# A change to a kernel

A Trainium2 kernel in Tile. Each change is traced through the code before it is run; then its result is given, and at the end why.

## The inputs

From the reference program:

~~~python
kernel_name = 'mk_adj_resnorm_d4_adj_512_a36b6e'
~~~

The reference program's inputs, by name, type and shape:

~~~text
x: float32 [2708, 512]
adj: float32 [2708, 2708]
L1_gnn_W_sa: float32 [512, 512]
L1_gnn_a_sa: float32 [1, 1024]
L1_gnn_W_gcnb: float32 [512, 512]
L1_gnn_b_gcnb: float32 [512]
L1_gnn_Wa: float32 [1, 1024]
L1_gnn_ba: float32 [1]
L1_gnn_Wb: float32 [1, 1024]
L1_gnn_bb: float32 [1]
L2_gnn_weight: float32 [4, 512, 512]
L3_gnn_W: float32 [512, 512]
L3_gnn_b: float32 [512]
~~~

## The kernel

This version passes the check below. Parts that the changes do not touch are left out, as marked.

~~~python
from contextlib import ExitStack
import concourse.bass as bass
import concourse.tile as tile
from concourse import mybir
from concourse._compat import with_exitstack
from concourse.masks import make_identity
F32 = mybir.dt.float32
BF = mybir.dt.bfloat16
AF = mybir.ActivationFunctionType
ALU = mybir.AluOpType
P = 128
EPS = 1e-5
NH = 1354
KT = 11
RANGES = [(0, 384), (384, 384), (768, 256), (1024, 330)]
RANGES0 = [(768, 256), (0, 384), (384, 384), (1024, 330)]
PLAIN = dict(P1=0, P7=1, P5=2, P6=3, P4=4, P3=5, P2=6)
FIRST = [("11", "B11", "a"), ("12", "B21", "a"), ("11", "B12", "b"), ("12", "B22", "b"),
# ... lines 19 to 29 stand in the diff
    nc = tc.nc
    N, D = x.shape
    NT = 2 * KT
    DC = D // P
    HD = D // 2
    assert N == 2 * NH and D == 512
    const = ctx.enter_context(tc.tile_pool(name="const", bufs=1))
    feat = ctx.enter_context(tc.tile_pool(name="feat", bufs=1))
    pool = ctx.enter_context(tc.tile_pool(name="pool", bufs=1))
    small = ctx.enter_context(tc.tile_pool(name="small", bufs=6))
    psum = ctx.enter_context(tc.tile_pool(name="psum", bufs=1, space=bass.MemoryType.PSUM))
    dram = ctx.enter_context(tc.tile_pool(name="dram", bufs=1, space=bass.MemoryType.DRAM))
    ident = const.tile([P, P], F32, name="ident")
# ... lines 43 to 54 left out
    gate = const.tile([P, NT, 2], F32, name="gate")
    rcol = const.tile([P, NT, 2], F32, name="rcol")
    rdeg = const.tile([P, NT], F32, name="rdeg")
    wab_sb = const.tile([P, 2 * DC, 2], F32, name="wab_sb")
# ... lines 59 to 73 stand in the diff
        return pool.tile([P, 384], F32, name=nm, tag="ring", bufs=RING)
    def tmp(nm):
        return pool.tile([P, 384], F32, name=nm, tag="tmp", bufs=NTMP)
    def trans(nm):
        return pool.tile([P, 384], F32, name=nm, tag="ring", bufs=RING)
    def nat(nm):
        return pool.tile([P, D], F32, name=nm, tag="nat", bufs=6)
    def mask_tile():
        return pool.tile([P, 384], BF, name="mask", tag="mask", bufs=6)
    def bank(nm, shape=None):
        return psum.tile(shape or [P, D], F32, name=nm, tag="x", bufs=8)
    events = []
# ... lines 86 to 136 stand in the diff
        q = x_source(src, k)[("B11", "B12", "B21", "B22").index(s)]
        t = b12_tile(k) if s == "B12" else new_x(s, k)
        eng.dma_start(out=t[:w], in_=q)
    def next_x(base, src, sums=0.95, halves=-0.25):
        q = nc.gpsimd
        for k in range(KT):
            f = k / KT
            if (k * P) < RANGES[-1][0]:
# ... lines 145 to 148 left out
                at(base - 0.85 + f, lambda k=k: x_load(src, k, "B21", q))
                at(base + 0.1 + f, lambda k=k: x_last(k))
            else:
                at(base + halves + 0.05 * (k - 8), lambda k=k: x_load(src, k, "B22", q))
# ... lines 153 to 173 stand in the diff
            pb = base + 7 * r - plain
            ph = PLAIN
            ks = range(nk)
            def load(ij, k, R0=R0, n=n, r=r, plain=plain):
                hi, hj = int(ij[0]) - 1, int(ij[1]) - 1
                w = wt(k)
# ... lines 180 to 196 stand in the diff
            def comb(dst, a, b, op, k, n=n, r=r, R0=R0):
                w = wt(k)
# ... lines 199 to 204 stand in the diff
            cw = {"s3": 0.3, "s1": 1.25, "s2": 2.1, "s4": 4.3}
            pw = {ij: (p + 0.3, f) for ij, (p, f) in when.items()}
            if plain:
                when = {"11": (-4.0, 0.2), "12": (-3.8, 0.2), "21": (-2.4, 0.4), "22": (-1.6, 0.4)}
                pw = {"11": (-0.9, 0.6), "12": (-0.3, 0.6), "21": (3.3, 0.9), "22": (4.1, 0.9)}
# ... lines 210 to 217 stand in the diff
                f = 0.75 * k / nk
                at(pb + cw["s3"] + f, lambda k=k, comb=comb: comb("s3", "11", "21", ALU.subtract, k))
                at(pb + cw["s1"] + f, lambda k=k, comb=comb: comb("21", "21", "22", ALU.add, k))
                at(pb + cw["s2"] + f, lambda k=k, comb=comb: comb("11", "21", "11", ALU.subtract, k))
                at(pb + cw["s4"] + f, lambda k=k, comb=comb: comb("11", "12", "11", ALU.subtract, k))
            B = {}
            def step(p, k, k0, k1, B=B, n=n, r=r):
                home, start = {"P1": ("u", 1), "P6": ("u", 0), "P7": ("c", 1), "P4": ("c", 0), "P5": ("d", 1),
                               "P3": ("d", 0), "P2": ("a", 1)}[p]
                w = wt(k)
                for c in range(2):
                    if k == k0 and start:
                        B[home, c] = bank("acc" + home)
                    nc.tensor.matmul(B[home, c][:, :n], X[STAT[p], k][:w, c * P : (c + 1) * P],
                                     A[r, MOV[p], k][:w, :n], start=bool(start and k == k0), stop=k == k1,
                                     skip_group_check=True)
            def plain_step(i, k, B=B, n=n, r=r):
                ij, st, home = FIRST[i]
# ... lines 236 to 241 left out
            if plain:
                for i in range(8):
                    for k in ks:
                        at(pb + i + k / nk, lambda i=i, k=k, step=plain_step: step(i, k))
            for p, i in ph.items() if not plain else ():
# ... lines 247 to 253 stand in the diff
                    at(pb + pos[k], lambda p=p, k=k, step=step, o=order: step(p, k, o[0], o[-1]))
            T = {}
            C = {}
# ... lines 257 to 260 left out
            def add(nm, t, other, h, e, T=T, B=B, C=C, n=n):
                for c in range(2):
                    o = B[other, c] if len(other) == 1 else T[other, c]
                    d = T[t, c] if nm == t else tmp(nm)
                    nc.vector.tensor_tensor(d[:, :n], T[t, c][:, :n], o[:, :n], ALU.add)
                    T[nm, c] = d
                    if h is not None:
                        C[h, 2 * e + c] = d
# ... lines 269 to 293 left out
    def layernorm(dsts, y, w, on_scalar=False):
        st = small.tile([P, 6], F32, name="st")
# ... lines 296 to 303 left out
        for d, c0, c1 in dsts:
# ... lines 305 to 308 left out
    def targets(t, direct, nm):
        if direct:
            k = t % KT
            return [(new_x("B11", k), 0, HD), (b12_tile(k), HD, D)]
        o = nat(nm)
        return [(o, 0, D)]
    def store(dst, dsts, w):
        for d, c0, c1 in dsts:
            nc.gpsimd.dma_start(out=dst[:, c0:c1], in_=d[:w])
    def cols(dsts, c):
        for d, c0, c1 in dsts:
            if c0 <= c * P < c1:
                return d[:, c * P - c0 : (c + 1) * P - c0]
    def untranspose(C, h, lo, w):
        ps = bank("ps_n")
        for c in range(DC):
            nc.tensor.transpose(ps[:w, c * P : (c + 1) * P], C[h, c][:, lo : lo + w], ident)
        return ps
    def transposed(dsts, w):
        ps = bank("ps_t", [P, DC, P])
        for c in range(DC):
            nc.tensor.transpose(ps[:, c, :w], cols(dsts, c)[:w], ident[:w, :w])
        t = pool.tile([P, DC, P], F32, name="xT", tag="xT", bufs=2)
        nc.scalar.copy(t[:, :, :w], ps[:, :, :w])
        return t
# ... lines 334 to 347 stand in the diff
    V = {}
    def tiles_of(R0, n):
# ... lines 350 to 356 stand in the diff
    def count_mask(R0, n, h, i, t=None, on_vector=False):
        w = wt(i % KT)
        t = cnt.pop((R0, h, i)) if t is None else t
# ... lines 360 to 374 left out
    def count_row(R0, n, h):
        ts = tiles_of(R0, n)
        r = small.tile([P, 2, 4], F32, name="r", bufs=2)
        ps = cnt.pop(h)
# ... lines 379 to 385 left out
    def spread_row(R0, n, h):
        r = cnt.pop((R0, h))
        pr = bank("pr")
        for j, q in enumerate(tiles_of(R0, n)):
# ... lines 390 to 400 stand in the diff
    def prep0(r, R0, n, h, hj, k, a):
        w = wt(k)
        t = trans("s")
        nc.vector.scalar_tensor_tensor(t[:w, :n], a[:w, :n], 0.0, row[R0, h][:w, :n], ALU.is_gt, ALU.mult)
        nc.vector.tensor_tensor(a[:w, :n], a[:w, :n], t[:w, :n], ALU.add)
    def run_sums(R0, n, h, after, quarters=True):
        ps = bank("rs", [P, 4])
# ... lines 408 to 411 left out
        ts = list(range(R0 // P, (R0 + n + P - 1) // P))
# ... lines 413 to 444 left out
    def done0(p0, dp, last, R0, n, h, C, tiles):
        for i, (t, lo, w) in enumerate(tiles):
            got = {}
            def a(t=t, got=got):
                got["x"] = fetch(X0[t])
            def b(t=t, lo=lo, w=w, got=got):
                ps = untranspose(C, h, lo, w)
                y = got["x"]
                nc.vector.scalar_tensor_tensor(y[:w], ps[:w], rd[t][:w], y[:w], ALU.mult, ALU.add)
                o = targets(t, last and not h, "o")
                layernorm(o, y, w, not last)
                store(X1[t], o, w)
            p = p0 + dp * i
# ... lines 458 to 464 stand in the diff
        for n in range(2):
            v = nat("va")
            nc.scalar.dma_start(out=v, in_=bcast(a_sa[:, n * D : (n + 1) * D], D))
            for c in range(DC):
                nc.vector.scalar_tensor_tensor(y, ws[c], 1.0, v, ALU.mult, ALU.mult,
# ... lines 470 to 484 stand in the diff
    for k in range(KT):
        f = k / KT
        at(-5.0 + f, lambda k=k: x0_load(k, "B11"))
        at(-4.5 + 0.3 * f, lambda k=k: x0_load(k, "B21"))
        at(-4.0 + 0.3 * f, lambda k=k: x0_load(k, "B12"))
        at(-3.0 + 0.3 * f, lambda k=k: x0_load(k, "B22"))
# ... lines 491 to 517 stand in the diff
            nc.vector.tensor_scalar(gate_x[:, q, j], sc[:, q, 2 + j], bab_sb[:, j : j + 1], None, ALU.add)
        s01 = small.tile([P, 4], F32, name="s01", bufs=2)
        nc.vector.tensor_scalar(s01[:, :m], sc[:, q, 0], 0.01, None, ALU.mult)
# ... lines 521 to 527 left out
    got1 = {}
    i = 0
    for R0, n in RANGES:
        for h in (1, 0):
# ... lines 532 to 541 stand in the diff
            h = int(ij[0]) - 1
# ... lines 543 to 549 stand in the diff
                nc.vector.scalar_tensor_tensor(d[:w, :n], a[:w, :n], 0.0, d[:w, :n], ALU.not_equal, ALU.add)
        for ij, p in (("11", -0.6), ("21", 0.05), ("22", 1.05), ("12", 3.6)):
            for k in range(KT):
                at(pb + p + 0.8 * k / KT, lambda ij=ij, k=k: tally(ij, k))
        def end(h):
            d = deg.pop((R0, h))
            ps = bank("ds", [P, 4])
            for i, q in enumerate(ts):
                wq = wt(q)
                nc.tensor.matmul(ps[:wq, i : i + 1], d[:, q * P - R0 : q * P - R0 + wq], ones_f, start=True, stop=True)
            for i, q in enumerate(ts):
                wq = wt(q)
# ... lines 562 to 568 stand in the diff
        for i, (t, lo, w) in enumerate(tiles):
            def b(t=t, lo=lo, w=w):
                pz = bank("pz", [P, 2])
                for c in range(DC):
                    nc.tensor.matmul(pz[:w], C[h, c][:, lo : lo + w], wab_sb[:, c, :], start=c == 0,
                                     stop=c == DC - 1)
                nc.vector.tensor_tensor(gate[:w, t, :], pz[:w], gate_x[:w, t, :], ALU.add)
                nc.scalar.activation(gate[:w, t, :], gate[:w, t, :], AF.Sigmoid)
                px = dense(lambda c: C[h, c][:, lo : lo + w], W[1], w)
                y = nat("y")
                nc.vector.tensor_tensor(y[:w], px[:w], vec[1][:w], ALU.add)
# ... lines 580 to 594 stand in the diff
        t = hj * KT + k
        e, f = trans("e"), trans("f")
        nc.scalar.activation(e[:w, :n], row[R0, h][0][:w, :n], AF.Exp, bias=neg_s[:w, t : t + 1])
        nc.scalar.activation(f[:w, :n], row[R0, h][1][:w, :n], AF.Exp, bias=neg_s01[:w, t : t + 1])
        nc.vector.tensor_tensor(e[:w, :n], e[:w, :n], f[:w, :n], ALU.min)
# ... lines 600 to 606 stand in the diff
            nc.vector.tensor_tensor(o, s, eps_col[:w, t : t + 1], ALU.add)
            nc.vector.reciprocal(o, o)
            nc.vector.tensor_tensor(o, o, gate[:w, t, 0:1], ALU.mult)
# ... lines 610 to 613 left out
    def done2(p0, dp, last, R0, n, h, C, tiles):
        gots = []
        for i, (t, lo, w) in enumerate(tiles):
            got = {}
            gots.append(got)
            def a(t=t, got=got):
                got["xb"] = fetch(XB[t])
            def b(t=t, lo=lo, w=w, got=got):
                px = dense(lambda c: C[h, c][:, lo : lo + w], W[2], w)
                y = got["xb"]
                nc.vector.scalar_tensor_tensor(y[:w], px[:w], rd[t][:w], y[:w], ALU.mult, ALU.add)
            def c(t=t, w=w, got=got):
                nc.scalar.activation(got["xb"][:w], got["xb"][:w], AF.Sigmoid)
            def d(t=t, w=w, got=got):
                got["x1"] = fetch(X1[t])
                y = got["x1"]
                nc.vector.tensor_tensor(y[:w], y[:w], got["xb"][:w], ALU.add)
                layernorm([(y, 0, D)], y, w)
# ... lines 632 to 645 stand in the diff
            q = p0 + g * m + 0.02 + 0.04 * i
            at(p - 0.3, a)
            at(p, b)
            at(q, c)
            at(q + 0.1, d)
# ... lines 651 to 729 stand in the diff
        if p < START:
            strict = len(nc.cur_bb.bb.instructions)
    last = {}
    for n, i in enumerate(list(nc.cur_bb.bb.instructions)[:3 * strict]):
        if i.engine in last:
            tc.add_manual_dep(i, last[i.engine].name,
# ... lines 736 to 739 left out
def kernel(x, adj, L1_gnn_W_sa, L1_gnn_a_sa, L1_gnn_W_gcnb, L1_gnn_b_gcnb, L1_gnn_Wa, L1_gnn_ba, L1_gnn_Wb,
# ... lines 741 to 761 left out
    for name, a in host.items():
        a = np.ascontiguousarray(a)
        arrays[f"in_{name}"] = a
        args.append(nc.dram_tensor(f"in_{name}", a.shape, mybir.dt.from_np(a.dtype), kind="ExternalInput").ap())
    args.append(nc.dram_tensor("out_0", host["x"].shape, F32, kind="ExternalOutput").ap())
# ... lines 767 to 770 left out
~~~

## The check

Each version is built for the chip and then run in the instruction-level simulator with its race detector on. The run must end, and the outputs must be finite and agree with the reference within bounds. A version can fail by a data race, a semaphore race, a deadlock, NaN or inf, wrong values, a read of memory that it has not written, or a refusal by the build. The simulator fills memory that was never written with NaN and refuses most reads of bytes that still belong to an earlier tile. Tile gives a tile its slot at its first write; tiles of one tag take their slots in the order in which the code first writes them, while other ready work may be reordered; a deadlock over slots is found when the kernel is built.

## Change 1, to the kernel above

~~~diff
--- before.py
+++ after.py
@@ -19,11 +19,18 @@
          ("21", "B11", "c"), ("22", "B21", "c"), ("21", "B12", "d"), ("22", "B22", "d")]
 STAT = dict(P1="B11", P7="T3", P5="T1", P6="T2", P2="B21", P4="T4", P3="B22")
 MOV = dict(P1="11", P7="s3", P5="21", P6="11", P2="12", P4="22", P3="11")
-RING = 42
+RING = 38
+NTMP = 17
+RANGES2 = [(0, 338), (676, 339)]
+ORDER2 = [["Q3", "Q2", "Q1", "Q6", "Q5", "Q7", "Q4"], ["Q1", "Q6", "Q7", "Q5", "Q4", "Q3", "Q2"]]
+OPS2 = dict(Q1=("11", "B11"), Q2=("12", "B21"), Q3=("s4", "B22"), Q4=("22", "T4"), Q5=("s1", "T1"),
+            Q6=("s2", "T2"), Q7=("s3", "T3"))
+K2 = 5
+SETS = ["B11", "B21", "B22", "T1", "T2", "T3", "T4"]
 START = 5.0
-NTMP = 9
 def wt(k):
     return min(P, NH - k * P) if k < KT else P
+HOME = [("A", 0), ("A", 1), ("A", 2), ("B", 0), ("B", 1), ("C", 0), ("C", 1), ("C", 2), ("D", 0), ("D", 1), ("R", 0)]
 @with_exitstack
 def gnn_kernel(ctx: ExitStack, tc: tile.TileContext, x, adjT, w_sa, a_sa, w_gcn, b_gcn, wab, bab, w_hop, w_out,
                b_out, out):
@@ -59,15 +66,24 @@
     bab_sb = const.tile([P, 2], F32, name="bab_sb")
     vmat = const.tile([P, DC, 4], F32, name="vmat")
     sc = const.tile([P, NT, 4], F32, name="sc")
-    nc.vector.memset(sc, 0.0)
+    sc2 = const.tile([P, NT, 2, 4], F32, name="sc2")
+    nc.vector.memset(sc2, 0.0)
     def feature(nm):
         return [dram.tile([wt(t % KT), D], F32, name=f"{nm}{t}", tag=f"{nm}{t}") for t in range(NT)]
     X1, XB, X2, Y0, Y1, Y2, X3 = (feature(nm) for nm in ("X1_", "XB_", "X2_", "Y0_", "Y1_", "Y2_", "X3_"))
     X0 = [x[h * NH + k * P : h * NH + k * P + wt(k), :] for h in range(2) for k in range(KT)]
     OUT = [out[h * NH + k * P : h * NH + k * P + wt(k), :] for h in range(2) for k in range(KT)]
-    X2T, X3T, SROW, DROW = ({(R0, h): dram.tile([c, w], F32, name=f"{nm}{R0}_{h}", tag=f"{nm}{R0}_{h}")
-                             for R0, w in RANGES for h in range(2)}
-                            for nm, c in (("X2T", D), ("X3T", D), ("SR", 2), ("DR", 1)))
+    SROW = {(R0, h): dram.tile([2, w], F32, name=f"SR{R0}_{h}", tag=f"SR{R0}_{h}")
+            for R0, w in RANGES for h in range(2)}
+    DROW = [dram.tile([1, NH], F32, name=f"DR{h}", tag=f"DR{h}") for h in range(2)]
+    X2T = {(g, h): dram.tile([D, 2 * n], F32, name=f"X2T{g}_{h}", tag=f"X2T{g}_{h}")
+           for g, (_, n) in enumerate(RANGES2) for h in range(2)}
+    X3T = {(g, h, s): dram.tile([D, n], F32, name=f"X3T{g}_{h}{s}", tag=f"X3T{g}_{h}{s}")
+           for g, (_, n) in enumerate(RANGES2) for h in range(2) for s in range(2)}
+    SUMS = ("s1", "s2", "s3", "s4")
+    SD = {m: dram.tile([NH, NH], F32, name=f"A{m}", tag=f"A{m}") for m in SUMS}
+    SE = {(m, g, s): dram.tile([HD, n], F32, name=f"E{m}{g}{s}", tag=f"E{m}{g}{s}")
+          for m in SUMS for g, (_, n) in enumerate(RANGES2) for s in range(2)}
     def bcast(src, n):
         return bass.AP(tensor=src.tensor, offset=src.offset, ap=[[0, P], [1, n]])
     def ring_tile(nm):
@@ -86,51 +102,46 @@
     def at(pos, fn):
         events.append((pos, len(events), fn))
     X = {}
-    def feat_tile(s, k):
-        if k < KT:
-            return feat.tile([P, HD], F32, name=f"{s}_{k}", tag=f"{s}_{k}")
-        return feat.tile([P, HD], F32, name=f"{s}_{k}", tag=f"e{k}_0")
-    EXT = {"T3": (1, 0), "T1": (1, 1), "T2": (2, 0), "B21": (2, 1), "T4": (3, 0), "B22": (3, 1)}
-    ext = {}
-    def ext_tile(s, k):
-        if s == "B11":
-            return feat.tile([P, HD], F32, name=f"eB{k}", tag=f"eB{k}")
-        i, half = EXT[s]
-        if (k, i) not in ext:
-            ext[k, i] = feat.tile([P, D], F32, name=f"e{k}_{i}", tag=f"e{k}_{i}")
-        return ext[k, i][:, half * HD : (half + 1) * HD]
-    def load_w(src, k):
+    groups = {}
+    def group(s, g):
+        shape = [P, HD] if g == "R" else [P, 3, HD]
+        groups[s, g] = (feat.tile(shape, F32, name=f"{s}{g}", tag=f"{s}{g}"), set())
+    def new_x(s, k):
+        X[s, k] = place(s, *HOME[k])
+        return X[s, k]
+    def place(s, g, i):
+        if (s, g) not in groups or i in groups[s, g][1]:
+            group(s, g)
+        t, used = groups[s, g]
+        used.add(i)
+        return t if g == "R" else t[:, i, :]
+    def spare_part(s, g):
+        return groups[s, g][0][:, 2, :]
+    def load_w(src):
         ts = []
         for c in range(DC):
-            t = feat.tile([P, D], F32, name=f"w{k}_{c}", tag=f"e{k}_{c}")
+            t = feat.tile([P, D], F32, name=f"w_{c}", tag=f"w_{c}")
             nc.scalar.dma_start(out=t, in_=src[c * P : (c + 1) * P, :])
             ts.append(t)
         return ts
-    def new_x(s, k):
-        X[s, k] = feat_tile(s, k) if k < KT else ext_tile(s, k)
-        return X[s, k]
     b12 = {}
     def x_sums(k):
         w = wt(k)
         b = b12.pop(k)
         b11, b22 = X["B11", k], X["B22", k]
-        for d, i, j in (("T1", b, b11), ("T2", b22, "T1"), ("T3", b22, b)):
-            j = X[j, k] if isinstance(j, str) else j
-            o = b if d == "T3" and ("B12", k) in X else new_x(d, k)
-            nc.vector.tensor_tensor(o[:w], i[:w], j[:w], ALU.subtract)
+        nc.vector.tensor_tensor(new_x("T1", k)[:w], b[:w], b11[:w], ALU.subtract)
+        nc.vector.tensor_tensor(new_x("T2", k)[:w], b22[:w], X["T1", k][:w], ALU.subtract)
+        X["T3", k] = b
+        nc.vector.tensor_tensor(b[:w], b22[:w], b[:w], ALU.subtract)
         X.pop(("B12", k), None)
     def x_last(k):
         w = wt(k)
         nc.vector.tensor_tensor(new_x("T4", k)[:w], X["B21", k][:w], X["T2", k][:w], ALU.subtract)
     def b12_tile(k):
-        b12[k] = pool.tile([P, HD], F32, name="b12", tag="b12", bufs=4)
+        b12[k] = place("T3", *HOME[k])
         return b12[k]
     def x_source(src, k):
-        if k < KT:
-            lo, hi = src[k], src[KT + k]
-        else:
-            e = (k - KT) * P
-            lo, hi = src[0][e : e + P, :], src[0][HD + e : HD + e + P, :]
+        lo, hi = src[k], src[KT + k]
         return lo[:, :HD], lo[:, HD:], hi[:, :HD], hi[:, HD:]
     def x_load(src, k, s, eng):
         w = wt(k)
@@ -153,21 +164,45 @@
                 at(base + max(halves, 0.1) + 0.05 * (k - 8), lambda k=k: x_load(src, k, "B21", q))
                 at(base + sums + 0.03 * (k - 8), lambda k=k: x_sums(k))
                 at(base + sums + 0.4 + 0.03 * (k - 8), lambda k=k: x_last(k))
-    def next_ext(base, src):
-        for k in (KT, KT + 1):
-            def go(k=k):
-                ext.clear() if k == KT else None
-                for s in ("B11",):
-                    x_load([src], k, s, nc.scalar)
-            at(base + 0.2, go)
-            def rest(k=k):
-                for s in ("B22", "B12", "B21"):
-                    x_load([src], k, s, nc.scalar)
-                x_sums(k)
-                x_last(k)
-            at(base + 1.05 + 0.2 * (k - KT), rest)
-    def sweep(base, nk, ranges, prep=None, extra=None, done=None, evac=None, ext_src=None, lead=0.0, first=False,
-              late=None, sums=False):
+    def next_x2(base, src, ext_src=None, one=False):
+        q = nc.gpsimd
+        m = RANGES2[1][0] // P
+        early = {"B11": (-5.8, m), "B12": (-4.8, m)}
+        if one:
+            early["B22"] = (-0.95, RANGES[-1][0] // P)
+        def go(s, ks, ext):
+            for k in ks:
+                x_load(src, k, s, q)
+            if ext and ext_src is not None:
+                c0 = HD if s in ("B12", "B22") else 0
+                for i, g in enumerate("BD"):
+                    r0 = (HD if s in ("B21", "B22") else 0) + i * P
+                    h = "T3" if s == "B12" else s
+                    if g == "D" and ks[-1] < 8:
+                        group(h, g)
+                    nc.scalar.dma_start(out=groups[h, g][0][:, 2, :], in_=ext_src[r0 : r0 + P, c0 : c0 + HD])
+        for s, p in (("B22", 0.0 if one else -1.95), ("B21", 0.02), ("B11", 1.6), ("B12", 1.8)):
+            ks = list(range(KT))
+            if s in early:
+                lo, m = early[s]
+                at(base + lo, lambda s=s, m=m: go(s, range(m), True))
+                ks = range(m, KT)
+            at(base + p, lambda s=s, ks=ks: go(s, ks, ks[0] == 0))
+        def sums(g):
+            i = slice(0, 2 if g in "BD" and ext_src is None else 3)
+            part = lambda t: t[: wt(KT - 1)] if g == "R" else t[:, i, :]
+            for s in ("T1", "T2", "T4"):
+                group(s, g)
+            t = {s: part(groups[s, g][0]) for s in SETS}
+            nc.vector.tensor_tensor(t["T1"], t["T3"], t["B11"], ALU.subtract)
+            nc.vector.tensor_tensor(t["T2"], t["B22"], t["T1"], ALU.subtract)
+            nc.vector.tensor_tensor(t["T3"], t["B22"], t["T3"], ALU.subtract)
+            nc.vector.tensor_tensor(t["T4"], t["B21"], t["T2"], ALU.subtract)
+            for s in ("T1", "T2", "T3", "T4"):
+                groups[s, g][1].update(range(3))
+        for i, g in enumerate("ACBDR"):
+            at(base + 3.2 + 0.5 * i, lambda g=g: sums(g))
+    def sweep(base, nk, ranges, prep=None, extra=None, done=None, first=False, late=None, sums=False, save=False):
         A, spare = {}, {}
         for r, (R0, n) in enumerate(ranges):
             plain = first and r == 0
@@ -180,17 +215,12 @@
                 if plain and ij == "22" and k >= KT - 8:
                     i = k - (KT - 8)
                     if i % 2 == 0:
-                        spare[i // 2] = feat.tile([P, D], F32, name="aw", tag=f"e{KT + 1}_{i // 2}")
+                        spare[i // 2] = feat.tile([P, D], F32, name="aw", tag=f"w_{i // 2}")
                     t = spare[i // 2][:, i % 2 * HD : i % 2 * HD + n]
                 else:
                     t = ring_tile("a" + ij)
-                if k < KT:
-                    j0 = hj * NH + k * P
-                    src = adjT[j0 : j0 + w, hi * NH + R0 : hi * NH + R0 + n]
-                else:
-                    e = hj * HD + (k - KT) * P
-                    src = ext_src[R0, hi][e : e + P, :]
-                nc.sync.dma_start(out=t[:w, :n], in_=src)
+                j0 = hj * NH + k * P
+                nc.sync.dma_start(out=t[:w, :n], in_=adjT[j0 : j0 + w, hi * NH + R0 : hi * NH + R0 + n])
                 A[r, ij, k] = t
             def prepare(ij, k, r=r, R0=R0, n=n):
                 prep(r, R0, n, int(ij[0]) - 1, int(ij[1]) - 1, k, A[r, ij, k])
@@ -199,6 +229,9 @@
                 if dst == "s3":
                     A[r, "s3", k] = ring_tile("s3")
                 nc.vector.tensor_tensor(A[r, dst, k][:w, :n], A[r, a, k][:w, :n], A[r, b, k][:w, :n], op)
+                if save:
+                    m = dst if dst == "s3" else {("21", "21"): "s1", ("11", "21"): "s2", ("11", "12"): "s4"}[dst, a]
+                    nc.gpsimd.dma_start(out=SD[m][k * P : k * P + w, R0 : R0 + n], in_=A[r, dst, k][:w, :n])
                 if sums and (dst, a) in (("21", "21"), ("11", "12")):
                     add_run(R0, int(dst == "21"), n, w, A[r, dst, k])
             when = {"11": (-1.0, 1.0), "21": (-0.4, 1.0), "22": (0.75, 0.8), "12": (3.2, 1.0)}
@@ -210,8 +243,8 @@
             for ij in ("11", "21", "22", "12"):
                 for k in ks:
                     p, f = when[ij]
-                    at(pb + p - lead + f * k / nk, lambda ij=ij, k=k, load=load: load(ij, k))
-                    if prep is not None and k < KT:
+                    at(pb + p + f * k / nk, lambda ij=ij, k=k, load=load: load(ij, k))
+                    if prep is not None:
                         p, f = pw[ij]
                         at(pb + p + f * k / nk, lambda ij=ij, k=k, prepare=prepare: prepare(ij, k))
             for k in ks if not plain else ():
@@ -247,7 +280,7 @@
                 order = list(ks)
                 pos = {k: i + k / nk for k in ks}
                 if p == "P1" and r == 0 and late is not None:
-                    order = [k for k in ks if not 8 <= k < KT] + [8, 9, 10]
+                    order = list(range(8)) + [8, 9, 10]
                     pos.update({k: i + j / nk for j, k in enumerate(order)})
                     pos.update({k: i + late + 0.05 * (k - 8) for k in (8, 9, 10)})
                 for k in ks:
@@ -334,14 +367,17 @@
     def dense(lhs, wts, w):
         ps = bank("ps_d")
         for c in range(DC):
-            nc.tensor.matmul(ps[:w], lhs(c), wts[c], start=c == 0, stop=c == DC - 1)
+            for n in range(len(wts) // DC):
+                r = wts[c] if len(wts) == DC else wts[2 * c + n]
+                o = ps[:w] if len(wts) == DC else ps[:w, n * HD : (n + 1) * HD]
+                nc.tensor.matmul(o, lhs(c), r, start=c == 0 and n == 0, stop=c == DC - 1, skip_group_check=True)
         return ps
     def fetch(src, nm="ld"):
         t = nat(nm)
         nc.sync.dma_start(out=t[: src.shape[0]], in_=src)
         return t
-    def store_T(dst, xT, lo, w):
-        nc.gpsimd.dma_start(out=dst[:, lo : lo + w].rearrange("(c p) i -> p c i", p=P), in_=xT[:, :, :w])
+    def store_T(dst, xT):
+        nc.gpsimd.dma_start(out=dst.rearrange("(c p) i -> p c i", p=P), in_=xT)
     S = [28.0 * s for s in range(8)]
     row, run, rd = {}, {}, {}
     cnt = {}
@@ -350,7 +386,7 @@
         return list(range(R0 // P, (R0 + n + P - 1) // P))
     def count_load(R0, n, h, i):
         w = wt(i % KT)
-        t = pool.tile([P, 384], F32, name="cl", tag="cl", bufs=4)
+        t = tmp("cl")
         j0 = (i // KT) * NH + (i % KT) * P
         nc.gpsimd.dma_start(out=t[:w, :n], in_=adjT[j0 : j0 + w, h * NH + R0 : h * NH + R0 + n])
         cnt[R0, h, i] = t
@@ -390,11 +426,11 @@
             w = wt(q)
             nc.tensor.transpose(pr[:, q * P - R0 : q * P - R0 + w], r[:w, 1, j : j + 1].to_broadcast([w, P]),
                                 ident[:w, :w])
-        row[R0, h] = ring_tile("row")
+        row[R0, h] = tmp("row")
         nc.scalar.copy(row[R0, h][:, :n], pr[:, :n])
     def add_run(R0, h, n, w, t):
         if (R0, h) not in run:
-            run[R0, h] = ring_tile("run")
+            run[R0, h] = tmp("run")
             nc.vector.tensor_copy(run[R0, h][:, :n], t[:, :n])
         else:
             nc.vector.tensor_tensor(run[R0, h][:w, :n], run[R0, h][:w, :n], t[:w, :n], ALU.add)
@@ -458,7 +494,7 @@
             at(p - 0.3, a)
             at(p, b)
     def start0():
-        ws = load_w(w_sa, KT)
+        ws = load_w(w_sa)
         nc.scalar.dma_start(out=wab_sb, in_=wab)
         nc.scalar.dma_start(out=bab_sb, in_=bcast(bab, 2))
         y = nat("vy")
@@ -470,15 +506,9 @@
                                                accum_out=vmat[:, c, n : n + 1])
         for c in range(DC):
             nc.vector.tensor_copy(vmat[:, c, 2:4], wab_sb[:, DC + c, :])
-    def spread_v(j):
-        ps = bank("pv")
-        for c in range(DC):
-            nc.tensor.transpose(ps[:, c * P : (c + 1) * P], vmat[:, c, j : j + 1].to_broadcast([P, P]), ident)
-        V[j] = feat.tile([P, D], F32, name=f"V{j}", tag=f"e{KT + 1}_{j}")
-        nc.scalar.copy(V[j], ps)
     def x0_load(k, s):
         if s == "B12":
-            X["B12", k] = b12[k] = X["T3", k] = feat_tile("T3", k)
+            X["B12", k] = b12_tile(k)
             nc.sync.dma_start(out=b12[k][: wt(k)], in_=x_source(X0, k)[1])
         else:
             x_load(X0, k, s, nc.scalar if s == "B11" else nc.sync)
@@ -491,27 +521,37 @@
         at(6.2 + 0.9 * f, lambda k=k: x_sums(k))
         at(7.5 + f, lambda k=k: x_last(k))
     at(9.3, start0)
-    for j in range(4):
-        at(11.2 + 0.4 * j, lambda j=j: spread_v(j))
     sweep(S[0], KT, RANGES0, prep=prep0, extra=extra0, done=done0, first=True, sums=True)
     next_x(S[1], X1)
     W = {}
     vec = {}
     def start1():
-        W[1] = load_w(w_gcn, KT)
+        W[1] = load_w(w_gcn)
         vec[1] = const.tile([P, D], F32, name="vec", tag="vec")
         nc.scalar.dma_start(out=vec[1], in_=bcast(b_gcn, D))
     at(S[1] - 1.0, start1)
     deg = {}
+    def spread_v():
+        homes = [spare_part(s, "B") for s in SETS] + [spare_part("B22", "D")]
+        for j in range(4):
+            ps = bank("pv")
+            for c in range(DC):
+                nc.tensor.transpose(ps[:, c * P : (c + 1) * P], vmat[:, c, j : j + 1].to_broadcast([P, P]), ident)
+            for e in range(2):
+                V[j, e] = homes[2 * j + e]
+                nc.scalar.copy(V[j, e], ps[:, e * HD : (e + 1) * HD])
+    at(S[1] + 0.5, spread_v)
     def score(t, w, got):
         x1 = got[t]
         junk = nat("vy")
         for j in range(4):
-            nc.vector.scalar_tensor_tensor(junk[:w], x1[:w], 1.0, V[j][:w], ALU.mult, ALU.mult,
-                                           accum_out=sc[:w, t, j : j + 1])
+            for e in range(2):
+                nc.vector.scalar_tensor_tensor(junk[:w, :HD], x1[:w, e * HD : (e + 1) * HD], 1.0, V[j, e][:w],
+                                               ALU.mult, ALU.mult, accum_out=sc2[:w, t, e, j : j + 1])
     def scores_end(R0, h, ts):
         q = slice(h * KT + ts[0], h * KT + ts[-1] + 1)
         m = len(ts)
+        nc.vector.tensor_tensor(sc[:, q, :], sc2[:, q, 0, :], sc2[:, q, 1, :], ALU.add)
         nc.vector.tensor_scalar(neg_s[:, q], sc[:, q, 1], -1.0, None, ALU.mult)
         nc.vector.tensor_scalar(neg_s01[:, q], sc[:, q, 1], -0.01, None, ALU.mult)
         for j in range(2):
@@ -532,10 +572,10 @@
             for k in tiles_of(R0, n):
                 def go(t=h * KT + k):
                     got1[t] = fetch(X1[t])
-                at(S[1] + 0.2 + i, go)
-                at(S[1] + 0.6 + i, lambda t=h * KT + k, w=wt(k): score(t, w, got1))
+                at(S[1] + 0.7 + 0.95 * i, go)
+                at(S[1] + 1.1 + 0.95 * i, lambda t=h * KT + k, w=wt(k): score(t, w, got1))
                 i += 1
-            at(S[1] + 0.62 + i - 1, lambda R0=R0, h=h, ts=tiles_of(R0, n): scores_end(R0, h, ts))
+            at(S[1] + 1.12 + 0.95 * (i - 1), lambda R0=R0, h=h, ts=tiles_of(R0, n): scores_end(R0, h, ts))
     def extra1(pb, r, R0, n, A):
         ts = tiles_of(R0, n)
         def tally(ij, k):
@@ -543,7 +583,7 @@
             w = wt(k)
             a = A[r, ij, k]
             if (R0, h) not in deg:
-                deg[R0, h] = d = ring_tile("deg")
+                deg[R0, h] = d = tmp("deg")
                 nc.vector.tensor_scalar(d[:w, :n], a[:w, :n], 0.0, None, ALU.not_equal)
             else:
                 d = deg[R0, h]
@@ -562,7 +602,7 @@
                 o = rdeg[:wq, h * KT + q : h * KT + q + 1]
                 nc.vector.tensor_scalar(o, ps[:wq, i : i + 1], 1.0, None, ALU.max)
                 nc.vector.reciprocal(o, o)
-                nc.gpsimd.dma_start(out=DROW[R0, h][0:1, q * P - R0 : q * P - R0 + wq].rearrange("a i -> i a"), in_=o)
+                nc.gpsimd.dma_start(out=DROW[h][0:1, q * P : q * P + wq].rearrange("a i -> i a"), in_=o)
         at(pb + 2.6, lambda: end(1))
         at(pb + 5.2, lambda: end(0))
     def done1(p0, dp, last, R0, n, h, C, tiles):
@@ -580,15 +620,17 @@
                 nc.scalar.mul(y[:w], y[:w], gate[:w, t, 1:2])
                 nc.gpsimd.dma_start(out=XB[t], in_=y[:w])
             at(p0 + dp * i, b)
-    sweep(S[1], KT, RANGES, extra=extra1, done=done1, late=0.85)
+    sweep(S[1], KT, RANGES, extra=extra1, done=done1, late=0.85, save=True)
     eps_col = const.tile([P, NT], F32, name="eps_col")
     def start2():
-        W[2] = load_w(w_sa, KT + 1)
         nc.scalar.activation(eps_col, g_col, AF.Exp)
         nc.vector.tensor_scalar(eps_col, eps_col, 1e-5, None, ALU.mult)
     at(S[2] - 1.9, start2)
     def start2b():
-        W[3] = load_w(w_hop[3], KT)
+        W[3] = load_w(w_hop[3])
+        W[2] = [spare_part(s, g) for s in ("T1", "T2", "T3", "T4") for g in "BD"]
+        for i, t in enumerate(W[2]):
+            nc.scalar.dma_start(out=t, in_=w_sa[i // 2 * P : (i // 2 + 1) * P, i % 2 * HD : (i % 2 + 1) * HD])
     at(S[2] + 2.5, start2b)
     def prep2(r, R0, n, h, hj, k, a):
         w = wt(k)
@@ -600,7 +642,7 @@
         nc.vector.scalar_tensor_tensor(a[:w, :n], a[:w, :n], 0.0, e[:w, :n], ALU.not_equal, ALU.mult)
     def extra2(pb, r, R0, n, A):
         def rows(h):
-            row[R0, h] = [ring_tile("row") for _ in range(2)]
+            row[R0, h] = [tmp("row") for _ in range(2)]
             for m in range(2):
                 nc.sync.dma_start(out=row[R0, h][m][:, :n], in_=bcast(SROW[R0, h][m : m + 1, :], n))
         def share(o, s, t, w):
@@ -632,14 +674,16 @@
                 nc.gpsimd.dma_start(out=X2[t], in_=y[:w])
             def e(lo=lo, w=w, got=got):
                 xT = transposed([(got["x1"], 0, D)], w)
-                store_T(X2T[R0, h], xT, lo, w)
+                for g, (i0, m) in enumerate(RANGES2):
+                    c0, c1 = max(R0 + lo, i0), min(R0 + lo + w, i0 + 2 * m)
+                    if c0 < c1:
+                        store_T(X2T[g, h][:, c0 - i0 : c1 - i0], xT[:, :, c0 - R0 - lo : c1 - R0 - lo])
                 got["xT"] = xT
             def f(t=t, w=w, got=got):
                 ps = dense(lambda c: got["xT"][:, c, :w], W[3], w)
-                o = targets(t, last and not h, "y0")
-                for tl, c0, c1 in o:
-                    nc.scalar.copy(tl[:w], ps[:w, c0:c1])
-                store(Y0[t], o, w)
+                o = nat("y0")
+                nc.scalar.copy(o[:w], ps[:w])
+                nc.gpsimd.dma_start(out=Y0[t], in_=o[:w])
             m = len(tiles)
             g = min(dp, 0.28)
             p = p0 + g * i
@@ -651,79 +695,226 @@
             at(q + 0.32 + 0.6 * dp * i, e)
             at(q + 0.5 + 0.6 * dp * i, f)
     sweep(S[2], KT, RANGES, prep=prep2, extra=extra2, done=done2, sums=True)
+    def split(h, r0, w):
+        out = []
+        r = r0
+        while r < r0 + w:
+            k = r // P
+            m = min(r0 + w, (k + 1) * P) - r
+            out.append((h * KT + k, r - k * P, r - r0, m))
+            r += m
+        return out
+    def store2(dst, o, h, r0, w):
+        for t, a, b, m in split(h, r0, w):
+            nc.gpsimd.dma_start(out=dst[t][a : a + m, :], in_=o[b : b + m, :])
+    def fetch2(src, h, r0, w):
+        o = nat("ld")
+        for t, a, b, m in split(h, r0, w):
+            nc.sync.dma_start(out=o[b : b + m, :], in_=src[t][a : a + m, :])
+        return o
+    def ext_sums(g):
+        n = RANGES2[g][1]
+        for s in range(2):
+            for q in range(2):
+                E = {}
+                for ij in ("11", "21", "22", "12"):
+                    E[ij] = ring_tile("a" + ij)
+                    e = (int(ij[1]) - 1) * HD + q * P
+                    nc.sync.dma_start(out=E[ij][:, :n], in_=X2T[g, int(ij[0]) - 1][e : e + P, s * n : (s + 1) * n])
+                E["s3"] = ring_tile("s3")
+                for m, o, a, b, op in (("s3", "s3", "11", "21", ALU.subtract), ("s1", "21", "21", "22", ALU.add),
+                                       ("s2", "11", "21", "11", ALU.subtract), ("s4", "12", "12", "11", ALU.subtract)):
+                    nc.vector.tensor_tensor(E[o][:, :n], E[a][:, :n], E[b][:, :n], op)
+                    nc.gpsimd.dma_start(out=SE[m, g, s][q * P : (q + 1) * P, :], in_=E[o][:, :n])
+    def sweep2(base, ext, done, extra=None):
+        nk = K2 + ext
+        u = 2 / 7
+        for g, (i0, n) in enumerate(RANGES2):
+            Q, C = {}, {}
+            for j, m in enumerate(ORDER2[g]):
+                b = base + 14 * g + 2 * j
+                op, st = OPS2[m]
+                Z, T, B = {}, {}, {}
+                def load(p, q, k, op=op, Z=Z, g=g, i0=i0, n=n):
+                    Z[p, q, k] = t = ring_tile("z")
+                    hi, hj = (None, None) if op[0] == "s" else (int(op[0]) - 1, int(op[1]) - 1)
+                    w = wt(KT - 1) if q == 2 else P
+                    if k < K2:
+                        r0, c0 = (q * K2 + k) * P, i0 + p * n
+                        src = SD[op] if hi is None else adjT[hj * NH : (hj + 1) * NH, hi * NH : (hi + 1) * NH]
+                        src = src[r0 : r0 + w, c0 : c0 + n]
+                    elif hi is None:
+                        src = SE[op, g, p][q * P : (q + 1) * P, :]
+                    else:
+                        src = X2T[g, hi][hj * HD + q * P : hj * HD + (q + 1) * P, p * n : (p + 1) * n]
+                    nc.sync.dma_start(out=t[:w, :n], in_=src)
+                for p, q, pos, f in ((0, 0, -3.0, 1.0), (1, 0, -2.5, 1.0), (1, 1, -1.3, 0.9), (0, 1, 1.6, 0.9)):
+                    for k in range(nk):
+                        at(b + u * (pos + f * k / nk), lambda p=p, q=q, k=k, f=load: f(p, q, k))
+                for p in (1, 0):
+                    at(b + u * (2.6 - 0.1 * p), lambda p=p, f=load: f(p, 2, 0))
+                def comb(o, x, y, op, k, Z=Z, n=n):
+                    if o == "s3":
+                        Z["s3", k] = ring_tile("s3")
+                    d = Z["s3", k] if o == "s3" else Z[o + (k,)]
+                    nc.vector.tensor_tensor(d[:, :n], Z[x + (k,)][:, :n], Z[y + (k,)][:, :n], op)
+                for o, x, y, op_, pos in (("s3", (0, 0), (1, 0), ALU.subtract, -0.5), ((1, 0), (1, 0), (1, 1), ALU.add, 0.6),
+                                          ((0, 0), (1, 0), (0, 0), ALU.subtract, 1.5),
+                                          ((0, 0), (0, 1), (0, 0), ALU.subtract, 4.05)):
+                    for k in range(nk):
+                        at(b + u * (pos + 0.8 * k / nk), lambda a=(o, x, y, op_, k), f=comb: f(*a))
+                def tsum(nm, x, y, T=T, st=st, nk=nk):
+                    for i in range(2):
+                        kk = min(3, nk - 3 * i)
+                        def get(v):
+                            if v[0] == "t":
+                                return T[v, i].rearrange("p (k d) -> p k d", d=P)[:, :kk, :]
+                            t = groups[st, "ABCD"[2 * (int(v[1]) - 1) + i]][0]
+                            c = int(v[2]) - 1
+                            return t[:, :kk, c * P : (c + 1) * P]
+                        T[nm, i] = ring_tile("t")
+                        nc.vector.tensor_tensor(get(nm), get(x), get(y), ALU.subtract)
+                for nm, x, y, pos in (("t3", "b22", "b12", -0.9), ("t1", "b12", "b11", 0.1), ("t2", "b22", "t1", 0.9),
+                                      ("t4", "b21", "t2", 1.9)):
+                    if g == j == 0:
+                        pos = max(pos, 0.4)
+                    at(b + u * pos, lambda a=(nm, x, y), f=tsum: f(*a))
+                def stat(v, k, T=T, st=st):
+                    i, kk = k // 3, k % 3
+                    if v[0] == "t":
+                        return T[v, i][:, kk * P : (kk + 1) * P]
+                    c = int(v[2]) - 1
+                    return groups[st, "ABCD"[2 * (int(v[1]) - 1) + i]][0][:, kk, c * P : (c + 1) * P]
+                def step(i, v, z, home, start, k, B=B, Z=Z, stat=stat, n=n, nk=nk):
+                    if start and k == 0:
+                        B[home] = bank("acc" + home)
+                    a = Z["s3", k] if z == "s3" else Z[z + (k,)]
+                    nc.tensor.matmul(B[home][:, :n], stat(v, k), a[:, :n], start=bool(start and k == 0),
+                                     stop=k == nk - 1, skip_group_check=True)
+                def rest(home, p, c, B=B, Z=Z, st=st, n=n):
+                    w = wt(KT - 1)
+                    nc.tensor.matmul(B[home][:, :n], groups[st, "R"][0][:w, c * P : (c + 1) * P], Z[p, 2, 0][:w, :n],
+                                     start=False, stop=True, skip_group_check=True)
+                for i, (v, z, home, start) in enumerate((
+                        ("b11", (0, 0), "u", 1), ("t3", "s3", "c", 1), ("t1", (1, 0), "d", 1), ("t2", (0, 0), "u", 0),
+                        ("t4", (1, 1), "c", 0), ("b22", (0, 0), "d", 0), ("b21", (0, 1), "a", 1))):
+                    for k in range(nk):
+                        at(b + u * (i + k / nk), lambda a=(i, v, z, home, start, k), f=step: f(*a))
+                for home, p, c, pos in (("c", 1, 0, 4.5), ("u", 1, 1, 4.7), ("d", 0, 1, 5.5), ("a", 0, 0, 6.5)):
+                    at(b + u * pos, lambda a=(home, p, c), f=rest: f(*a))
+                src, dst = {(0, "Q6"): ("Q1", "Q1"), (0, "Q4"): ("Q1", "Q1"), (1, "Q6"): ("Q1", "U"), (1, "Q7"): ("U", "V"),
+                            (1, "Q4"): ("V", "V"), (1, "Q3"): ("U", "U"), (1, "Q2"): ("Q1", "Q1")}.get((g, m), (None, m))
+                def leave(p, c, home, first, B=B, Q=Q, src=src, dst=dst, n=n):
+                    if not first:
+                        s_, d = Q[dst, p, c], Q[dst, p, c]
+                    elif src is None:
+                        Q[dst, p, c] = tmp("q")
+                        nc.scalar.copy(Q[dst, p, c][:, :n], B[home][:, :n])
+                        return
+                    else:
+                        s_ = Q[src, p, c]
+                        d = s_ if dst == src else tmp("q")
+                        Q[dst, p, c] = d
+                    nc.vector.tensor_tensor(d[:, :n], s_[:, :n], B[home][:, :n], ALU.add)
+                for p, c, home, first, pos in ((0, 0, "u", 1, 1.02), (1, 1, "c", 1, 2.02), (1, 1, "d", 0, 3.02),
+                                               (1, 0, "u", 1, 4.02), (0, 1, "u", 1, 4.03), (1, 1, "u", 0, 4.9),
+                                               (1, 0, "c", 0, 5.02), (0, 1, "d", 0, 6.02), (0, 0, "a", 0, 7.02)):
+                    at(b + u * pos, lambda a=(p, c, home, first), f=leave: f(*a))
+                after = {(0, "Q1"): [("Q2", "Q1")], (0, "Q5"): [("Q5", "Q1"), ("Q3", "Q5")],
+                         (0, "Q7"): [("Q5", "Q7"), ("Q1", "Q7")],
+                         (1, "Q5"): [("U", "Q5"), ("Q5", "V")]}.get((g, m), [])
+                def add(x, y, p, c, Q=Q, n=n):
+                    nc.vector.tensor_tensor(Q[x, p, c][:, :n], Q[x, p, c][:, :n], Q[y, p, c][:, :n], ALU.add)
+                for p, c, pos in ((1, 1, 5.1), (1, 0, 5.2), (0, 1, 6.2), (0, 0, 7.1)):
+                    for i, (x, y) in enumerate(after):
+                        at(b + u * (pos + 0.05 * i), lambda a=(x, y, p, c), f=add: f(*a))
+                fin = {(0, "Q5"): (0, "Q2", "Q3"), (0, "Q4"): (1, "Q1", "Q5"), (1, "Q4"): (1, "V", "Q5"),
+                       (1, "Q2"): (0, "Q1", "U")}.get((g, m))
+                if fin is not None:
+                    h, lo_, hi_ = fin
+                    def cc(s, c, Q=Q, lo_=lo_, hi_=hi_):
+                        return Q[hi_ if c >= 2 else lo_, s, c % 2]
+                    tiles = [(s, lo, min(P, n - lo)) for s in range(2) for lo in range(0, n, P)]
+                    done(b + 2.1, 0.15 if (g, h) != (1, 0) else 0.12, g, i0, n, h, cc, tiles)
+            if extra is not None:
+                extra(base + 14 * g, g, i0, n)
+    def untranspose2(cc, s, lo, w):
+        ps = bank("ps_n")
+        for c in range(DC):
+            nc.tensor.transpose(ps[:w, c * P : (c + 1) * P], cc(s, c)[:, lo : lo + w], ident)
+        return ps
+    at(S[2] + 20.0, lambda: ext_sums(0))
+    at(S[3] + 5.0, lambda: ext_sums(1))
     def hop_done(dst):
-        def done(p0, dp, last, R0, n, h, C, tiles):
-            for i, (t, lo, w) in enumerate(tiles):
-                def b(t=t, lo=lo, w=w):
-                    ps = untranspose(C, h, lo, w)
-                    o = targets(t, last and not h, "y")
-                    for tl, c0, c1 in o:
-                        nc.scalar.copy(tl[:w], ps[:w, c0:c1])
-                    store(dst[t], o, w)
+        def done(p0, dp, g, i0, n, h, cc, tiles):
+            for i, (s, lo, w) in enumerate(tiles):
+                def b(s=s, lo=lo, w=w):
+                    ps = untranspose2(cc, s, lo, w)
+                    o = nat("y")
+                    nc.scalar.copy(o[:w], ps[:w])
+                    store2(dst, o, h, i0 + s * n + lo, w)
                 at(p0 + dp * i, b)
         return done
-    def done5(p0, dp, last, R0, n, h, C, tiles):
-        for i, (t, lo, w) in enumerate(tiles):
+    def done5(p0, dp, g, i0, n, h, cc, tiles):
+        for i, (s, lo, w) in enumerate(tiles):
             got = {}
-            def a(t=t, got=got):
-                got["x"] = fetch(X2[t])
-            def b(t=t, lo=lo, w=w, got=got):
-                ps = untranspose(C, h, lo, w)
+            r0 = i0 + s * n + lo
+            def a(r0=r0, w=w, got=got):
+                got["x"] = fetch2(X2, h, r0, w)
+            def b(s=s, lo=lo, w=w, r0=r0, got=got):
+                ps = untranspose2(cc, s, lo, w)
                 y = got["x"]
                 nc.vector.tensor_tensor(y[:w], ps[:w], y[:w], ALU.add)
-                o = targets(t, last and not h, "o")
-                layernorm(o, y, w)
-                store(X3[t], o, w)
+                o = nat("o")
+                layernorm([(o, 0, D)], y, w, True)
+                store2(X3, o, h, r0, w)
                 got["o"] = o
-            def c(lo=lo, w=w, got=got):
-                store_T(X3T[R0, h], transposed(got["o"], w), lo, w)
+            def c(s=s, lo=lo, w=w, got=got):
+                store_T(X3T[g, h, s][:, lo : lo + w], transposed([(got["o"], 0, D)], w)[:, :, :w])
             p = p0 + dp * i
             at(p - 0.3, a)
             at(p, b)
             at(p + 0.5, c)
     for s, hop, src, done in ((3, 2, Y0, hop_done(Y1)), (4, 1, Y1, hop_done(Y2)), (5, 0, Y2, done5)):
-        next_x(S[s], src, *((1.3, 0.3) if s == 3 else (0.95, -0.25)))
-        next_ext(S[s], w_hop[hop])
-        sweep(S[s], KT + 2, RANGES, done=done, ext_src=X2T, late=1.4 if s == 3 else 0.85)
-    next_x(S[6], X3)
+        next_x2(S[s], src, w_hop[hop], s == 3)
+        sweep2(S[s], 1, done)
+    next_x2(S[6], X3)
     def start6():
-        W[6] = load_w(w_out, KT)
+        W[6] = load_w(w_out)
         vec[6] = const.tile([P, D], F32, name="vec", tag="vec")
         nc.scalar.dma_start(out=vec[6], in_=bcast(b_out, D))
     at(S[6] + 2.0, start6)
-    def extra6(pb, r, R0, n, A):
-        def rows(h):
-            row[R0, h] = ring_tile("row")
-            nc.sync.dma_start(out=row[R0, h][:, :n], in_=bcast(DROW[R0, h], n))
-        for h in range(2):
-            at(pb + 3.0, lambda h=h: rows(h))
-    def done6(p0, dp, last, R0, n, h, C, tiles):
-        def pre(c):
-            t = trans("x3T")
-            nc.sync.dma_start(out=t[:, :n], in_=X3T[R0, h][c * P : (c + 1) * P, :])
-            y = C[h, c]
+    def done6(p0, dp, g, i0, n, h, cc, tiles):
+        def rows(s):
+            row[g, h, s] = ring_tile("row")
+            nc.sync.dma_start(out=row[g, h, s][:, :n], in_=bcast(DROW[h][0:1, i0 + s * n : i0 + (s + 1) * n], n))
+        def pre(s, c):
+            t = ring_tile("x3T")
+            nc.sync.dma_start(out=t[:, :n], in_=X3T[g, h, s][c * P : (c + 1) * P, :])
+            y = cc(s, c)
             nc.vector.tensor_tensor(y[:, :n], y[:, :n], t[:, :n], ALU.add)
-            nc.vector.tensor_tensor(y[:, :n], y[:, :n], row[R0, h][:, :n], ALU.mult)
+            nc.vector.tensor_tensor(y[:, :n], y[:, :n], row[g, h, s][:, :n], ALU.mult)
             nc.vector.tensor_tensor(y[:, :n], y[:, :n], t[:, :n], ALU.add)
-        order = (2, 3, 0, 1)
-        early = {(1, 2): -0.95, (1, 3): -0.9, (0, 2): -1.05, (0, 3): -1.0}
-        for j, c in enumerate(order):
-            at(p0 + early.get((h, c), 0.01 * j), lambda c=c: pre(c))
-        for i, (t, lo, w) in enumerate(tiles):
+        for s in range(2):
+            at(p0 - 0.6, lambda s=s: rows(s))
+            for c in range(DC):
+                at(p0 + 0.4 * s + 0.05 * c, lambda s=s, c=c: pre(s, c))
+        for i, (s, lo, w) in enumerate(tiles):
             got = {}
-            def a(t=t, got=got):
-                got["x"] = fetch(X3[t])
-            def b(t=t, lo=lo, w=w, got=got):
-                px = dense(lambda c: C[h, c][:, lo : lo + w], W[6], w)
+            r0 = i0 + s * n + lo
+            def a(r0=r0, w=w, got=got):
+                got["x"] = fetch2(X3, h, r0, w)
+            def b(s=s, lo=lo, w=w, r0=r0, got=got):
+                px = dense(lambda c: cc(s, c)[:, lo : lo + w], W[6], w)
                 y = nat("y")
                 nc.vector.tensor_tensor(y[:w], px[:w], vec[6][:w], ALU.add)
                 nc.vector.scalar_tensor_tensor(y[:w], y[:w], 0.0, got["x"][:w], ALU.max, ALU.add)
-                layernorm([(y, 0, D)], y, w)
-                nc.sync.dma_start(out=OUT[t], in_=y[:w])
-            p = p0 + 0.2 + dp * i
+                layernorm([(y, 0, D)], y, w, True)
+                nc.sync.dma_start(out=out[h * NH + r0 : h * NH + r0 + w, :], in_=y[:w])
+            p = p0 + 0.4 + (0.25 if dp > 0.13 else 0.15) * i
             at(p - 0.3, a)
             at(p, b)
-    sweep(S[6], KT, RANGES, extra=extra6, done=done6, late=0.85)
+    sweep2(S[6], 0, done6)
     strict = 0
     for p, _, fn in sorted(events, key=lambda e: e[:2]):
         fn()
~~~

### Trace

1. Hunks in order.
- Constants: RING 42→38, NTMP 9→17, RANGES2, ORDER2, OPS2, K2, HOME.
- `sc2` is added, the memset moves to it, and new DRAM tiles appear (SD, SE, X2T, X3T, DROW).
- `feat` becomes grouped tiles `[P,3,HD]` per set, and b12 lives in T3's tag.
- `next_x2` loads whole sets and `sums(g)`.
- `sweep` loses ext and gains `save`.
- `dense` takes eight half-weights.
- `cl`, `run`, `deg` and the `row` tiles of `spread_row` and `extra2` move to tag tmp.
- `V` moves to spare thirds, and scoring is done in two halves.
- W[2] goes into spare thirds.
- `done2` stores Y0 and splits X2T.
- `sweep2` and `ext_sums` are new, and `hop_done`, `done5`, `done6` are rewritten, for stages 3 to 6.

2. Space, bytes per partition.
- Before: ring 64512, tmp 13824, cl 6144, b12 4096, nat 12288, mask 4608, xT 4096, sets 77·1024=78848, e-tiles 16384, eB 2048. Sum 206848.
- After: ring 58368, tmp 26112, nat 12288, mask 4608, xT 4096, sets 7·13·1024=93184, w 8192. Sum 206848, the same.
- Only `sc2` (704) is extra. The Trainium skill's SBUF page gives about 208 KiB, which leaves about 6,000 for const and small. The printed const tiles (ident 512, vec 2048, sc 352, sc2 704, gate, rcol, rdeg, eps_col and others) come to roughly 4.3 KB. Part of const is left out; no overflow shows.

3. Does a group replaced early lose data? `new_x("B21",0)` runs at 28-0.85=27.15, while P2 of the last range reads `X["B21",2]` at 21+6+2/11=27.18. X still names the old tile. Its slot is released only after all its accessors, so the new write waits. The matmul needs its adjacency tile as VectorE has rewritten it and nothing of the new B21 tile, so there is no cycle. For k=3 the load stands at 27.42, after k=4's read at 27.36.

4. Spare thirds. HOME puts k=3,4 in B and 8,9 in D, so index 2 is free in both. `spread_v` at S1+0.5 needs T4's B group: x_last(3) is at S1+0.37. The last score is at 1.1+0.95·21=21.05, and W[2] overwrites T1..T4 at S2+2.5, later. W[2] is read through the old T3 tile until `done2` ends, while the B12 load at S3-4.8 asks for a new one. That load waits for the slot. The W[2] reads need only tmp tiles and banks, so no circle forms.

5. `dense` with eight pieces: start only at c=0,n=0; n=1 at c=0 has start False. The Trainium skill's PSUM page says the first flag clears the bits of the whole bank on the written quadrants, and a clear bit overwrites. So columns 256..511 are overwritten at c=0 and then added. Correct.

6. `sc` lost its memset. `scores_end` writes `sc[:, q, :]` on all partitions from `sc2`, which is zeroed, so the rows past 74 are finite.

7. Saved sums. The pairs ("21","21"), ("11","21"), ("11","12") name s1, s2, s4, and s3 by dst. Sweep 1 has no prep, so raw adjacency goes in. `ext_sums` computes the same four. ext_sums(0) at S2+20 reads columns 0..675, written by ranges 0 and 1 (up to 768), done near S2+17. ext_sums(1) at S3+5 follows the last range. The first loads for g=0 and g=1 stand at S3-0.86 and S3+13.1, both later.

8. Inner product by hand, g=0, Q3, nk=6. Columns are 0..337 and 338..675; g=1 has 676..1014 and 1015..1353, ending exactly at 1354. Rows are q·640+k·128 for k<5, k=5 is the extension and q=2 the 74-row rest. Groups "ABCD"[2·half+i] match HOME, and extension rows r0=0/128 (+HD) land in B and D third 2, as `SE[...q*P]` and X2T rows do.
   - s3 at -0.5 is before s1 at 0.6. s2 at 1.5 is after b11's steps (0..1). s4 at 4.05 is after t2's last step at 3.83.
   - Outputs: (0,0)=P1+a. (1,1)=P7+P5+(P1+P6+rest), u leaving at 4.9 after the rest at 4.7. (1,0)=U at 4.02 plus c with its rest at 4.5. (0,1)=U plus d with its rest at 5.5. Each term enters once.

9. Outer sums. For g=0, Q2+=Q1 precedes Q1+=Q6; then Q5+=Q1, Q3+=Q5 (C12), Q5+=Q7 (C22), Q1+=Q7+Q4 (C21). For g=1, U=Q1+Q6, V=U+Q7, U+=Q5, Q5+=V, V+=Q4, U+=Q3, Q1+=Q2. All four quadrants agree with fin's (lo, hi).

10. tmp slots. In g=0, Q3, Q2, Q1, Q5 hold 16. Q7 asks for four more from 10.29; one is free, and the others come as the h=0 tiles finish (hop from 10.1, done6 from 10.5). Those readers need earlier data and a bank, and in done6 also ring tiles (`x3T` and `row`): Q7 holds u, c, d, leaving five of 8. Is there a circle? The c bank's later matmul waits for its leave, while the finishing transposes are independent. None found. In g=1, Q1, U, V, Q5 make 16 of 17.

11. Ring slots. One leaf peaks near 24 z + s3 6 + t 8 + rest 2 = 40 in total. By the time (0,1) is loading at 1.6..2.5, P7 at 1..2 has freed s3, and P7 needs none of the later tiles. In the old-style sweep, 11, 21 and s3 hold 33; the sixth "22" waits for P7 k=0, which is independent of it. The moved tiles (row, run, deg) no longer take ring slots.

12. Source order for `next_x2`, stages 4 to 6. h=1 tiles finish at 24.1+0.75=24.85, before B22 at 26.05. h=0 of g=0 finishes at 10.85, before B11 rows 0..639 at 22.2. h=0 of g=1 finishes at 28.7, before 29.6. Group reads: Q3's rest at 25.86 precedes the B22 reload. Q2's at 27.86 precedes 28.02. `sums` end at 5.2, and the first T reader, Q6, starts its tsum at 5.74.

13. Stage 3 differs: B22 rows 8..10 load at S3+0.0 and B21 at S3+0.02, where the old schedule had 0.3. Y0 for h=1 of the last range must be traced before that. The p0 and dp given to `done2` are in left-out lines. If h=1 is complete at step 5, then f of the last tile falls around S2+26.5..28. The old code's x_sums at S3+1.3..1.36 already required h=0 to be stored, which bounds the loads at 1.6 and 1.8. The h=1 case cannot be settled from the print.

14. Uninitialised parts. The last sweep has ext None, and `sums` takes slice(0,2) for B and D; nk=5 makes kk 3 and 2. R is cut to 74 rows. With B11, T3 and B22 early, `group(h, g)` creates D, and later loads at index 0 and 1 reuse it. Unwritten thirds are not read.

15. Weighing: arithmetic, lifetimes and slots hold. The riskiest access is the stage 3 load of Y0 at S3+0.0, resting on unseen positions; next is tmp's turnover at Q7, which closes by the `done` reads from 10.1 on. No certain fault was found, so the forecast is a pass, with an unwritten Y0 read as the likeliest alternative.

Verdict before the run: it passes the check (chance of passing: 75 in 100).

### Result

The version passed the check. It also gave the right result on a Trainium2 chip.

## Why change 1 passed

A near version read memory that it had not written, or went out of bounds:

~~~text
RuntimeError: Attempt to read data for sbuf tensor B22D_10384 (id: 2123) accessed memory that's potentially conflicting with
  - B22D_4235 (line 108, id: 948)
~~~

From that version to this one:

~~~diff
--- before.py
+++ after.py
@@ -178,6 +178,8 @@
                 for i, g in enumerate("BD"):
                     r0 = (HD if s in ("B21", "B22") else 0) + i * P
-                    t = place("T3" if s == "B12" else s, g, 2)
-                    nc.scalar.dma_start(out=t, in_=ext_src[r0 : r0 + P, c0 : c0 + HD])
+                    h = "T3" if s == "B12" else s
+                    if g == "D" and ks[-1] < 8:
+                        group(h, g)
+                    nc.scalar.dma_start(out=groups[h, g][0][:, 2, :], in_=ext_src[r0 : r0 + P, c0 : c0 + HD])
         for s, p in (("B22", 0.0 if one else -1.95), ("B21", 0.02), ("B11", 1.6), ("B12", 1.8)):
             ks = list(range(KT))
~~~

Each set keeps rows in grouped tiles. HOME puts k=8 and 9 in D at 0 and 1; the extension rows take third 2. In stage 3 (`one` true) B22's early load covers k=0..7, so no D row opens a new D tile before the extension is written.

The near version called `place(..., g, 2)`. Once a set's group exists, `place` opens a new one only if the index is already in `used`. Index 2 was not: row loads add 0 and 1, and `spare_part` adds nothing. The extension therefore went to the old B22 D tile. Later k=8 found 0 in `used` and opened a new tile whose third 2 nobody wrote. The message fits: the read of B22D_10384 meets bytes still belonging to B22D_4235. Likely the first such read is Q3's `tsum` of b22, with `kk` = 3.

This version runs `group(h, g)` when `g == "D" and ks[-1] < 8`, with an empty `used`, so k=8 and 9 join the same tile. B needs no such line, because early k=3 opens it; a full load has already opened D by k=8. B11 and T3, early with last k=4, get the same protection.

The rule, that a write belongs to the tile object it was issued on, comes from the code and the message.

The trace in hindsight. Step 14 decided it: it says that `group(h, g)` creates D and that indices 0 and 1 reuse it. It does not ask what `place` would have done, and step 15 names a different access as the riskiest.



Step 13 rested on left-out positions of `done2`; the pass settles its doubt whether Y0 for h=1 is stored before the S3+0.0 load. Step 2 left part of the const pool unsummed; the build had room. Step 7's "near S2+17" also leans on unseen positions. Steps 10 and 11 found no circle over slots without following every waiter; the successful build settles that.

To carry over. Where one tile is filled in parts by loads traced at different times, follow which tile object each part lands in, and check that the first write of a round, whichever part it is, opens the new tile.
